# Multi-layer graph neural network over 3125 nodes and 50000 edges

A Trainium2 kernel in raw Bass, and a series of changes to it. Each change is traced through the code, then its result is given.

The kernel first turns the edge list into a matrix of edge counts, in 125 groups of 625 columns: the vector engine builds one-hot tiles, the tensor engine multiplies them into PSUM, the scalar engine casts each group to 8-bit floats in one of four staging slots, and the sync engine copies the slot into `counts`. A second pass under `many > 0` moves any count above 16 whole into an fp16 plane kept in DRAM and leaves zero in its 8-bit place. Layers 0 to 10 then run in seven chunks of node blocks, with matmuls and transposes on the tensor engine and normalisation, activations and high/low splits on the scalar and vector engines. Residual rows stream through two buffers by DMA. Everything is ordered by explicit counting semaphores, some of which are given a starting value by the sync engine.

## The inputs

The reference program's inputs, by name, type and shape:

~~~text
x: float32 [3125, 128]
src: int32 [50000]
dst: int32 [50000]
L0_gnn_W_self0: float32 [128, 128]
L0_gnn_b0: float32 [128]
L0_gnn_W_neigh0: float32 [128, 128]
L0_gnn_W_self1: float32 [128, 128]
L0_gnn_b1: float32 [128]
L0_gnn_W_neigh1: float32 [128, 128]
L1_gnn_W: float32 [128, 128]
L1_gnn_b: float32 [128]
L1_gnn_Wres: float32 [128, 128]
L1_gnn_bres: float32 [128]
L2_gnn_W1: float32 [128, 128]
L2_gnn_b1: float32 [128]
L2_gnn_W2: float32 [128, 128]
L2_gnn_b2: float32 [128]
L2_gnn_W3: float32 [128, 128]
L2_gnn_b3: float32 [128]
L3_gnn_weight: float32 [128, 256]
L3_gnn_bias: float32 [128]
~~~

## The kernel

This version passes the check below. Parts that the changes do not touch are left out, as marked.

~~~python
from contextlib import ExitStack
import concourse.bass as bass
from concourse import mybir
ALU = mybir.AluOpType
ACT = mybir.ActivationFunctionType
AX = mybir.AxisListType
F32 = mybir.dt.float32
F16 = mybir.dt.float16
F8 = mybir.dt.float8e4
U8 = mybir.dt.uint8
I32 = mybir.dt.int32
NODES, D, EDGES = 3125, 128, 50000
B = 125
K = NODES // B
J = 25
G = NODES // J
GB = B // J
TILES = EDGES // B
EB = 4
ER = TILES // EB
GW = K * J
GSTEP = 1000
RING = 4
STAGE = 4
MANY = 16
CHUNKS = [4, 4, 4, 4, 3, 3, 3]
NC = len(CHUNKS)
FIRST = [sum(CHUNKS[:c]) for c in range(NC)]
LAST_LAYER = 10
LN_BOUND = 11.32
EPS = 1e-5
KIND = {0: "norm", 1: "relu", 2: "norm", 3: "tanh", 4: "tanh", 5: "tanh", 6: "tanh_norm",
        7: "relu", 8: "relu", 9: "norm", 10: "out"}
ROW_KINDS = ("norm", "tanh_norm", "out")
GCN = {3, 4, 5, 6, 7, 8, 9}
FIXED_SCALE = {1: 2.0 ** 11, 3: 2.0 ** 14, 4: 2.0 ** 13, 5: 2.0 ** 13, 6: 2.0 ** 13,
               7: 2.0 ** 11, 10: 2.0 ** 11}
WEIGHTS = ["L0_gnn_W_self0", "L0_gnn_W_neigh0", "L0_gnn_W_self1", "L0_gnn_W_neigh1", "L1_gnn_W",
           "L1_gnn_Wres", "L2_gnn_W1", "L2_gnn_W2", "L2_gnn_W3"]
COL_BIASES = ["L0_gnn_b0", "L1_gnn_b", "L1_gnn_bres", "L2_gnn_b1", "L2_gnn_b2"]
ROW_BIASES = {2: "L0_gnn_b1", 9: "L2_gnn_b3", 10: "L3_gnn_bias"}
RES_LAYERS = [0, 2, 6, 9, 10]
XT_LAYERS = {0, 2, 6, 9}
UT_LAYERS = {1, 2, 3, 4, 5, 6, 7, 8}
ACT_LAYERS = {1, 3, 4, 5, 6, 7, 8}
def number(layer, c):
    return layer * NC + c
def upto(q, layers):
    return sum(1 for i in range(q + 1) if i // NC in layers)
def stage_uses(j):
    return len(range(j, G, STAGE))
def blocks_upto(m):
    return m // NC * K + FIRST[m % NC] + CHUNKS[m % NC]
def stores_upto(m):
    return len(range(m, NC - 1, -2))
FIRST_TILE, COUNT, UPTO, BEFORE = range(4)
LIMITS = [(0, TILES - 1), (1, TILES), (1, TILES * G), (0, TILES * G)]
CONSTS = 10 + 2 * len(FIXED_SCALE)
class Count:
    def __init__(self):
        self.value = 0
    def add(self, by=1):
        self.value += by
        return self.value
def build(nc, t, out):
    ctx = ExitStack()
    with ctx:
        def sb(name, shape, dt=F32):
            return ctx.enter_context(nc.sbuf_tensor(name, shape, dt))
        def sem(name):
            return ctx.enter_context(nc.semaphore(name))
        counts_u8 = sb("counts", [128, G * GW], U8)
        counts = counts_u8[:, :].bitcast(F8).rearrange("p (g k j) -> p g k j", g=G, k=K)
        parts = sb("parts", [128, 2 * K * 2 * D], F16)
        parts_v = parts[:, :].rearrange("p (u k a f) -> p u k a f", u=2, k=K, a=2)
        xt = sb("xt", [128, NODES])
        ut = sb("ut", [128, NODES])
        yt = sb("yt", [128, NODES])
        inv_deg = sb("inv_deg", [128, NODES])
        dinv = sb("dinv", [128, NODES])
        xres = sb("xres", [128, 2, 4, D])
        many_blk = sb("many_blk", [128, GB * GW], F16)
        agg_sb = sb("agg_sb", [128, 4 * B])
        tmp = sb("tmp", [128, 4 * B])
        h = sb("h", [128, 4, D])
        ident = sb("ident", [128, 128])
        ones = sb("ones", [128, 128], F16)
        dinv_rows = sb("dinv_rows", [128, 2, K])
        scale = sb("scale", [128, LAST_LAYER + 1])
        unscale = sb("unscale", [128, LAST_LAYER + 1])
        stats = sb("stats", [128, 4, 6])
        mean_var = sb("mean_var", [128, 4, 2])
        std = sb("std", [128, 4])
        rstd = sb("rstd", [128, 4])
        shift = sb("shift", [128, 4])
        eps_col = sb("eps_col", [128, 1])
        one_col = sb("one_col", [128, 1])
        many_bias = sb("many_bias", [128, 1])
        wts = sb("wts", [128, 13, D])
        biases = sb("biases", [128, len(COL_BIASES)])
        brow = sb("brow", [128, D])
        table = sb("table", [1, G * 4], I32)
# ... lines 103 to 106 left out
        def lend(owner, n, dt, size):
            buf, at = pools[owner]
            pools[owner][1] = at + -(-n * size // 32) * 32
            assert pools[owner][1] <= buf.shape[1], owner
            return buf[:, at:at + n * size].bitcast(dt)
        key_cols = lend("ut", TILES, F32, 4)
        lo_cols = lend("ut", TILES, F32, 4)
# ... lines 114 to 117 left out
        over = lend("ut", G, F32, 4)
        staged_u8 = lend("ut", STAGE * GW, U8, 1)
        hot_key = lend("parts", RING * GW, F16, 2)
        junk = lend("parts", 2 * GW, F16, 2)
        many_f = lend("yt", GW, F32, 4)
        staged_many = sb("staged_many", [128, STAGE * GW], F16)
        src_i = lend("yt", EB * B, I32, 4)
        dst_i = lend("yt", EB * B, I32, 4)
# ... lines 126 to 146 left out
        ps = ctx.enter_context(nc.psum_tensor("ps", [128, 8, 512], F32))
# ... lines 148 to 153 left out
        many_dram = nc.dram_tensor("many_plane", (B, G * GW), F16, kind="Internal").ap()
        x_dram = nc.dram_tensor("x_stream", (NODES, D), F32, kind="Internal").ap()
        def in_dram(ap, c):
            return ap.rearrange("(k p) f -> p k f", p=B)[:, FIRST[c]:FIRST[c] + CHUNKS[c], :]
        w = {n: wts[:, i, :] for i, n in enumerate(
            ["s0", "n0", "s1", "n1", "W", "Wres", "W1", "W2", "W3", "negWW", "n3", "s3", "WT"])}
        NEIGH_W = {1: "n0", 2: "n1", 3: "W", 4: "W", 5: "W", 6: "W", 7: "W1", 8: "W2", 9: "W3", 10: "n3"}
        SELF_W = {1: "s0", 2: "s1", 3: "negWW", 4: "negWW", 5: "negWW", 6: "negWW", 10: "s3"}
        COL_BIAS = {1: 0, 3: 1, 4: 1, 5: 1, 6: 1, 7: 3, 8: 4}
# ... lines 163 to 169 left out
        group_out = sem("group_out")
        stored = [sem(f"stored{j}") for j in range(STAGE)]
        hots2, steps_done2, group_out2 = sem("hots2"), sem("steps_done2"), sem("group_out2")
        stored2 = [sem(f"stored2_{j}") for j in range(STAGE)]
        many_stored = [sem(f"many_stored{j}") for j in range(STAGE)]
        split2 = sem("split2")
        many_in, many_used = sem("many_in"), sem("many_used")
        flag_sum, flag_ps, flag_ok = sem("flag_sum"), sem("flag_ps"), sem("flag_ok")
        deg_sum, deg_used, sqrt_deg, dinv_ok = sem("deg_sum"), sem("deg_used"), sem("sqrt_deg"), sem("dinv_ok")
        drows_ps, drows_ok = sem("drows_ps"), sem("drows_ok")
        x_in = [sem("x_in0"), sem("x_in1")]
        x_biased = sem("x_biased")
        x_new = sem("x_new")
        x_out = [sem("x_out0"), sem("x_out1")]
        bias_in = sem("bias_in")
        agg_done = sem("agg_done")
        agg_normed = sem("agg_normed")
        dense_done = sem("dense_done")
        act_ok = sem("act_ok")
        x4_ok, rows_done = sem("x4_ok"), sem("rows_done")
        ut_ok, y_ok = sem("ut_ok"), sem("y_ok")
        var_ok, std_ok, shift_ok = sem("var_ok"), sem("std_ok"), sem("shift_ok")
        relu_ok, h_ok = sem("relu_ok"), sem("h_ok")
        turned, xt_ok = sem("turned"), sem("xt_ok")
        hi_ok, lo_ok = sem("hi_ok"), sem("lo_ok")
        block = ctx.enter_context(nc.Block())
        def cols(c):
            return slice(B * FIRST[c], B * (FIRST[c] + CHUNKS[c]))
        def width(c):
            return B * CHUNKS[c]
        def chunk_rows(bank, c):
            return bank[0:B, 0:CHUNKS[c] * D].rearrange("p (k f) -> p k f", f=D)
        def res_index(layer, c):
            return RES_LAYERS.index(layer) * NC + c
        def load_group(eng, g, *which):
            return [eng.value_load(table[0:1, bass.ds(g * 4 + i, 1)], min_val=LIMITS[i][0], max_val=LIMITS[i][1])
                    for i in which]
        def tile_column(cols, tile):
            tile = nc.s_assert_within(tile, 0, TILES - 1,
                                      skip_runtime_bounds_check_because="the table holds only such tiles")
            return cols[0:B, bass.ds(tile, 1)]
        def load_flag(eng):
            eng.wait_ge(flag_ok, 1)
            return eng.value_load(flag[0:1, 0:1], min_val=0, max_val=1)
        @block.sync
        def _(sp):
            sp.dma_start(src_i[0:ER], t["src"].rearrange("(r c) -> r c", r=ER)).then_inc(edges_in, 16)
            sp.dma_start(dst_i[0:ER], t["dst"].rearrange("(r c) -> r c", r=ER)).then_inc(edges_in, 16)
            sp.sem_inc(steps_done, RING)
            sp.sem_inc(group_out, 2)
            for i, n in enumerate(WEIGHTS):
                sp.dma_start(wts[:, i, :], t[n]).then_inc(weights_in, 16)
            sp.dma_start(w3raw, t["L3_gnn_weight"]).then_inc(weights_in, 16)
            for i, n in enumerate(COL_BIASES):
                sp.dma_start(biases[:, i:i + 1], t[n].rearrange("(f o) -> f o", o=1)).then_inc(weights_in, 16)
            for c in range(2):
                sp.dma_start(xres[0:B, c, 0:CHUNKS[c], :], in_dram(t["x"], c)).then_inc(x_in[c], 16)
            def to_counts(g, j, ready, done):
                sp.wait_ge(ready, g + 3)
                sp.dma_start(counts_u8[0:B, bass.ds(g * GW, GW)],
                             staged_u8[0:B, j * GW:(j + 1) * GW]).then_inc(done[j], 16)
            def to_many_dram(g, j):
                sp.dma_start(many_dram[0:B, bass.ds(g * GW, GW)],
                             staged_many[0:B, j * GW:(j + 1) * GW]).then_inc(many_stored[j], 16)
            with sp.Fori(0, G // STAGE) as r:
                for j in range(STAGE):
                    to_counts(r * STAGE + j, j, group_out, stored)
            to_counts(G - 1, 0, group_out, stored)
            many = load_flag(sp)
            with sp.If(many > 0):
                sp.sem_inc(steps_done2, RING)
                sp.sem_inc(group_out2, 2)
                with sp.Fori(0, G // STAGE) as r:
                    for j in range(STAGE):
                        to_counts(r * STAGE + j, j, group_out2, stored2)
                        to_many_dram(r * STAGE + j, j)
                to_counts(G - 1, 0, group_out2, stored2)
                to_many_dram(G - 1, 0)
                for j in range(STAGE):
                    sp.wait_ge(many_stored[j], 16 * stage_uses(j))
            def load(layer, c):
                m = res_index(layer, c)
                if layer == 0:
                    sp.wait_ge(h_ok, m - 1)
                elif m - 2 < NC:
                    sp.wait_ge(h_ok, m - 1)
                else:
                    sp.wait_ge(x_out[m % 2], 16 * stores_upto(m - 2))
                if layer in (6, 9, 10):
                    sp.wait_ge(x_out[(m - NC) % 2], 16 * stores_upto(m - NC))
                source = t["x"] if layer in (0, 2) else x_dram
                sp.dma_start(xres[0:B, m % 2, 0:CHUNKS[c], :], in_dram(source, c)).then_inc(x_in[m % 2], 16)
            def store(layer, c):
                m = res_index(layer, c)
                sp.wait_ge(x_new, m + 1 - NC)
                if layer < LAST_LAYER:
                    sp.wait_ge(h_ok, m + 1)
                target = out if layer == LAST_LAYER else x_dram
                sp.dma_start(in_dram(target, c), xres[0:B, m % 2, 0:CHUNKS[c], :]).then_inc(x_out[m % 2], 16)
            order = [(l, c) for l in RES_LAYERS for c in range(NC)]
            for i in range(2, len(order) + 1):
                if i < len(order):
                    load(*order[i])
                if order[i - 1][0] >= 2:
                    store(*order[i - 1])
            last = res_index(LAST_LAYER, NC - 1)
            for m in (last - 1, last):
                sp.wait_ge(x_out[m % 2], 16 * stores_upto(m))
        @block.gpsimd
        def _(pool):
            any_type = dict(allow_small_or_imprecise_dtypes=True)
            pool.iota(iota_lo, pattern=[[1, 128]], base=0, channel_multiplier=0, **any_type).then_inc(consts, 1)
            pool.iota(pcol[:, :], pattern=[[1, 1]], base=0, channel_multiplier=1, **any_type).then_inc(consts, 1)
            pool.iota(tile_no.rearrange("p (b r) -> p b r", b=EB), pattern=[[1, EB], [EB, ER]], base=0,
                      channel_multiplier=0, **any_type).then_inc(consts, 1)
            pool.iota(iota_key, pattern=[[1, GW]], base=0, channel_multiplier=0, **any_type).then_inc(consts, 1)
            pool.iota(group_base, pattern=[[GSTEP, G]], base=0, channel_multiplier=0, **any_type).then_inc(consts, 1)
            pool.memset(ones[:, :], 1.0).then_inc(consts, 1)
            pool.memset(ones_f[:, :], 1.0).then_inc(consts, 1)
            pool.memset(eps_col[:, :], EPS).then_inc(consts, 1)
            pool.memset(one_col[:, :], 1.0).then_inc(consts, 1)
            pool.memset(many_bias[:, :], -float(MANY)).then_inc(consts, 1)
            for i, (layer, s) in enumerate(FIXED_SCALE.items()):
# ... lines 293 to 296 left out
            def many_blocks(c):
                with pool.If(many > 0):
                    for b in range(FIRST[c], FIRST[c] + CHUNKS[c]):
                        n = blocks_read.add()
                        if n == 1:
                            for j in range(STAGE):
                                pool.wait_ge(many_stored[j], 16 * stage_uses(j))
                        else:
                            pool.wait_ge(many_used, K * min(n - 1, K) + 2 * K * max(n - 1 - K, 0))
                        pool.dma_start(many_blk[0:B, :], many_dram[:, b * GB * GW:(b + 1) * GB * GW]
                                       ).then_inc(many_in, 16)
# ... lines 308 to 330 left out
        def _(v):
# ... lines 332 to 336 left out
            def floor_div(target, value, by):
                v.tensor_scalar(target, value, 1.0 / by, -(0.5 - 0.5 / by), ALU.mult, ALU.add).then_inc(vec, 1)
                v.wait_ge(vec, n.add())
                v.tensor_scalar(target, target, 12582912.0, None, ALU.add).then_inc(vec, 1)
                v.wait_ge(vec, n.add())
                v.tensor_scalar(target, target, -12582912.0, None, ALU.add).then_inc(vec, 1)
                v.wait_ge(vec, n.add())
# ... lines 344 to 365 left out
            v.wait_ge(vec, n.add(2 * EB))
            v.sem_inc(index_ok, 1)
            for i, (target, bank) in enumerate(((key_cols, 4), (lo_cols, 5))):
                v.wait_ge(setup_ps, i + 1)
# ... lines 370 to 394 left out
            v.tensor_copy(table[0:1, :].rearrange("o (g i) -> o i g", i=4),
                          ps[0:1, 4, 0:4 * G].rearrange("o (i g) -> o i g", i=4)).then_inc(table_ok, 1)
            v.wait_ge(weights_in, 16 * (len(WEIGHTS) + 1 + len(COL_BIASES)))
            def absolute(target, source):
                v.scalar_tensor_tensor(out=target, in0=source, scalar=-1.0, in1=source,
                                       op0=ALU.mult, op1=ALU.max).then_inc(vec, 1)
# ... lines 401 to 405 left out
            v.wait_ge(vec, n.add(7))
            v.sem_inc(index_ok, 1)
            v.wait_ge(setup_ps, 5)
            v.tensor_copy(wts[:, 10:13, :], ps[:, 5, 0:3 * D].rearrange("p (i f) -> p i f", i=3)).then_inc(vec, 1)
            v.wait_ge(vec, n.add())
            v.wait_ge(setup_ps, 6)
            v.scalar_tensor_tensor(out=bound[:, 3:5], in0=ps[:, 6, 0:2], scalar=LN_BOUND, in1=bound[:, 0:2],
                                   op0=ALU.mult, op1=ALU.add).then_inc(vec, 1)
            v.wait_ge(vec, n.add())
            v.sem_inc(index_ok, 1)
            v.wait_ge(setup_ps, 7)
            v.tensor_scalar(w["negWW"], ps[:, 4, 0:D], -1.0, None, ALU.mult).then_inc(vec, 1)
            v.tensor_tensor(bound[:, 5:6], ps[:, 7, 0:1], bound[:, 2:3], ALU.add).then_inc(vec, 1)
            v.wait_ge(vec, n.add(2))
            v.tensor_scalar(bound[:, 3:6], bound[:, 3:6], 1e-20, 3e38, ALU.max, ALU.min).then_inc(vec, 1)
            v.wait_ge(vec, n.add())
            v.tensor_scalar(bits[:, 0:3], bound[:, 3:6].bitcast(I32), 23, None,
                            ALU.logical_shift_right).then_inc(vec, 1)
            v.wait_ge(vec, n.add())
            v.tensor_scalar(bits[:, 3:6], bits[:, 0:3], -1.0, 268.0, ALU.mult, ALU.add).then_inc(vec, 1)
            v.tensor_scalar(bits[:, 0:3], bits[:, 0:3], -14.0, None, ALU.add).then_inc(vec, 1)
            v.wait_ge(vec, n.add(2))
            v.tensor_scalar(bits[:, 0:6], bits[:, 0:6], 23, None, ALU.logical_shift_left).then_inc(vec, 1)
            v.wait_ge(vec, n.add())
            for i, layer in enumerate((2, 8, 9)):
                v.tensor_copy(scale[:, layer:layer + 1], bits[:, 3 + i:4 + i].bitcast(F32)).then_inc(vec, 1)
                v.tensor_copy(unscale[:, layer:layer + 1], bits[:, i:i + 1].bitcast(F32)).then_inc(vec, 1)
            v.wait_ge(vec, n.add(6))
            v.sem_inc(index_ok, 1)
            def one_hots(g, ready, done):
                first, tiles, before = load_group(v, g, FIRST_TILE, COUNT, BEFORE)
                with v.Fori(0, tiles) as i:
                    step = before + i
                    v.wait_ge(done, step + 1)
                    v.tensor_scalar(hot_src[0:B, bass.ds((step % RING) * 128, 128)], iota_lo[0:B],
                                    tile_column(lo_cols, first + i), None, ALU.is_equal)
                    v.tensor_scalar(hot_key[0:B, bass.ds((step % RING) * GW, GW)], iota_key[0:B],
                                    group_base[0:B, bass.ds(g, 1)], tile_column(key_cols, first + i),
                                    ALU.add, ALU.is_equal).then_inc(ready, 1)
            with v.Fori(0, G) as g:
                one_hots(g, hots, steps_done)
            v.wait_ge(group_out, G + 2)
            v.tensor_reduce(over_sum[0:B, :], over[0:B], AX.X, ALU.add).then_inc(flag_sum, 1)
            v.wait_ge(flag_ps, 1)
            v.tensor_scalar(flag[0:1, 0:1], ps[0:1, 4, 0:1], 0.0, None, ALU.is_gt).then_inc(flag_ok, 1)
            many = load_flag(v)
            def split_group(g, r, j):
                one_hots(g, hots2, steps_done2)
                upto_end, = load_group(v, g, UPTO)
                v.wait_ge(steps_done2, upto_end + RING)
                v.wait_ge(stored2[j], 16 * r)
                v.wait_ge(many_stored[j], 16 * r)
                got = flat[0:B, (j % 2) * 1024:(j % 2) * 1024 + GW]
                high = staged_many[0:B, j * GW:(j + 1) * GW]
                v.tensor_scalar(many_f[0:B], got, float(MANY), None, ALU.is_gt).then_inc(split2, 1)
                v.wait_ge(split2, g * 2 + 1)
                v.tensor_tensor(high, many_f[0:B], got, ALU.mult).then_inc(split2, 1)
                v.wait_ge(split2, g * 2 + 2)
                v.tensor_copy(many_f[0:B, 0:1], high[:, 0:1])
                v.tensor_tensor(staged_u8[0:B, j * GW:(j + 1) * GW].bitcast(F8), got, high,
                                ALU.subtract, saturate=False).then_inc(group_out2, 1)
            with v.If(many > 0):
                with v.Fori(0, G // STAGE) as r:
                    for j in range(STAGE):
                        split_group(r * STAGE + j, r, j)
                split_group(G - 1, G // STAGE, 0)
            def residual_rows(layer, c):
                return xres[0:B, res_index(layer, c) % 2, 0:CHUNKS[c], :]
            def norm(layer, c):
                q, m = number(layer, c), res_index(layer, c)
                xr = residual_rows(layer, c)
                if layer in ROW_BIASES:
                    v.wait_ge(x_biased, upto(q, ROW_BIASES))
                else:
                    v.wait_ge(x_in[m % 2], 16 * (m // 2 + 1))
                if layer > 0:
                    if layer == 6:
                        v.wait_ge(rows_done, c + 1)
                    else:
                        v.wait_ge(dense_done, q - NC + 1)
                    v.tensor_tensor(xr, chunk_rows(rows_ps, c), xr, ALU.add).then_inc(x_new, 1)
                    if layer == LAST_LAYER:
                        return
                    v.wait_ge(x_new, m - NC + 1)
                nb = CHUNKS[c]
                for k in range(nb):
                    v.bn_stats(stats[0:B, k, :], xr[:, k, :]).then_inc(vec, 1)
                v.wait_ge(vec, n.add(nb))
                for k in range(nb):
                    v.bn_aggr(mean_var[0:B, k, :], stats[0:B, k, :]).then_inc(var_ok, 1)
                v.wait_ge(var_ok, blocks_upto(m))
                v.wait_ge(std_ok, m + 1)
                v.reciprocal(rstd[0:B, 0:nb], std[0:B, 0:nb]).then_inc(vec, 1)
                v.wait_ge(vec, n.add())
                v.scalar_tensor_tensor(out=shift[0:B, 0:nb], in0=mean_var[0:B, 0:nb, 0], scalar=-1.0,
                                       in1=rstd[0:B, 0:nb], op0=ALU.mult, op1=ALU.mult).then_inc(shift_ok, 1)
            def low_part_rows(layer, c):
                q = number(layer, c)
                v.wait_ge(hi_ok, q + 1)
                if layer in (2, 6):
                    for k in range(CHUNKS[c]):
                        ins = v.scalar_tensor_tensor(
                            out=parts_v[0:B, layer % 2, FIRST[c] + k, 1, :], in0=h[0:B, k, :],
                            scalar=dinv_rows[0:B, layer // 6, FIRST[c] + k:FIRST[c] + k + 1],
                            in1=parts_v[0:B, layer % 2, FIRST[c] + k, 0, :], op0=ALU.mult, op1=ALU.subtract)
                    ins.then_inc(lo_ok, 1)
                else:
                    blk = slice(FIRST[c], FIRST[c] + CHUNKS[c])
                    v.scalar_tensor_tensor(
                        out=parts_v[0:B, layer % 2, blk, 1, :], in0=h[0:B, 0:CHUNKS[c], :],
                        scalar=FIXED_SCALE[layer + 1], in1=parts_v[0:B, layer % 2, blk, 0, :],
                        op0=ALU.mult, op1=ALU.subtract).then_inc(lo_ok, 1)
            for c in range(NC):
# ... lines 519 to 556 left out
                    v.wait_ge(y_ok, c + 1)
                v.tensor_tensor(s, s, yt[:, i], ALU.subtract).then_inc(vec, 1)
                v.wait_ge(vec, n.add())
                v.tensor_tensor(s, s, xt[:, i], ALU.subtract).then_inc(vec, 1)
                v.wait_ge(vec, n.add())
                v.tensor_tensor(yt[:, i], yt[:, i], s, ALU.add).then_inc(vec, 1)
                v.wait_ge(vec, n.add())
                done = x4_ok if layer == 6 else vec
                v.tensor_tensor(xt[:, i], xt[:, i], yt[:, i], ALU.add).then_inc(done, 1)
                if layer != 6:
                    v.wait_ge(vec, n.add())
            def scaled_input(layer, c):
                i = cols(c)
                nxt = layer + 1
                if KIND[layer] == "relu":
                    v.wait_ge(act_ok, upto(number(layer, c), ACT_LAYERS))
                if KIND[layer] in ROW_KINDS:
                    v.wait_ge(xt_ok, upto(number(layer, c), XT_LAYERS))
                if nxt in GCN:
                    v.scalar_tensor_tensor(out=ut[:, i], in0=xt[:, i], scalar=scale[:, nxt:nxt + 1],
                                           in1=dinv[:, i], op0=ALU.mult, op1=ALU.mult).then_inc(ut_ok, 1)
                else:
                    v.tensor_scalar(ut[:, i], xt[:, i], scale[:, nxt:nxt + 1], None, ALU.mult).then_inc(ut_ok, 1)
            def low_part_cols(layer, c):
                q = number(layer, c)
                blk = slice(FIRST[c], FIRST[c] + CHUNKS[c])
                v.wait_ge(hi_ok, q + 1)
                v.tensor_tensor(parts_v[0:B, layer % 2, blk, 1, :], chunk_rows(turn_ps[q % 2], c),
                                parts_v[0:B, layer % 2, blk, 0, :], ALU.subtract).then_inc(lo_ok, 1)
            for layer in range(1, LAST_LAYER + 1):
                for c in range(NC):
                    normalise(layer, c)
                    if KIND[layer] in ("tanh", "tanh_norm"):
                        advance(layer, c)
                    if KIND[layer] in ROW_KINDS:
                        norm(layer, c)
                        if layer < LAST_LAYER:
                            low_part_rows(layer, c)
                        if layer in UT_LAYERS:
                            scaled_input(layer, c)
                    else:
                        scaled_input(layer, c)
                        low_part_cols(layer, c)
        @block.scalar
        def _(act):
            act.wait_ge(table_ok, 1)
            act.wait_ge(consts, CONSTS)
            def take_group(g, r, j):
                upto_end, = load_group(act, g, UPTO)
                act.wait_ge(steps_done, upto_end + RING)
                act.wait_ge(stored[j], 16 * r)
                got = flat[0:B, (j % 2) * 1024:(j % 2) * 1024 + GW]
                act.wait_ge(group_out, g + 1)
                act.activation(junk[0:B, (j % 2) * GW:(j % 2 + 1) * GW], got, ACT.Relu, bias=many_bias[0:B],
                               accum_out=over[0:B, bass.ds(g, 1)])
                act.activation(staged_u8[0:B, j * GW:(j + 1) * GW].bitcast(F8), got, ACT.Copy,
                               saturate=False).then_inc(group_out, 1)
            with act.Fori(0, G // STAGE) as r:
                for j in range(STAGE):
                    take_group(r * STAGE + j, r, j)
            take_group(G - 1, G // STAGE, 0)
            def norm(layer, c):
                q, m, nb = number(layer, c), res_index(layer, c), CHUNKS[c]
                act.wait_ge(var_ok, blocks_upto(m))
                act.activation(std[0:B, 0:nb], mean_var[0:B, 0:nb, 1], ACT.Sqrt,
                               bias=eps_col[0:B]).then_inc(std_ok, 1)
                if m > 0:
                    before = number(RES_LAYERS[(m - 1) // NC], (m - 1) % NC)
                    act.wait_ge(turned, before + 1)
                    act.wait_ge(lo_ok, before + 1)
                act.wait_ge(shift_ok, m + 1)
                done = relu_ok if layer == 2 else h_ok
                for k in range(nb):
                    ins = act.activation(h[0:B, k, :], xres[0:B, m % 2, k, :], ACT.Relu,
                                         bias=shift[0:B, k:k + 1], scale=rstd[0:B, k:k + 1])
                ins.then_inc(done, 1)
                if layer == 2:
                    act.wait_ge(relu_ok, c + 1)
                    act.activation(h[0:B, 0:nb, :], h[0:B, 0:nb, :], ACT.Tanh).then_inc(h_ok, 1)
                act.wait_ge(h_ok, m + 1)
                if layer in (2, 6):
                    act.wait_ge(drows_ok, 2)
                    for k in range(nb):
                        ins = act.activation(parts_v[0:B, layer % 2, FIRST[c] + k, 0, :], h[0:B, k, :], ACT.Copy,
                                             scale=dinv_rows[0:B, layer // 6, FIRST[c] + k:FIRST[c] + k + 1])
                    ins.then_inc(hi_ok, 1)
                else:
                    act.activation(parts_v[0:B, layer % 2, FIRST[c]:FIRST[c] + nb, 0, :], h[0:B, 0:nb, :],
                                   ACT.Copy, scale=FIXED_SCALE[layer + 1]).then_inc(hi_ok, 1)
                act.wait_ge(turned, q + 1)
                act.activation(xt[:, cols(c)], turn_ps[q % 2][:, 0:width(c)], ACT.Copy).then_inc(xt_ok, 1)
            for c in range(NC):
                norm(0, c)
                act.wait_ge(deg_used, c + 1)
                act.activation(dinv[:, cols(c)], deg_ps[c % 2][:, 0:width(c)], ACT.Sqrt,
                               bias=one_col[:, :]).then_inc(sqrt_deg, 1)
            act.wait_ge(index_ok, 6)
            for layer in range(1, LAST_LAYER):
                for c in range(NC):
                    q = number(layer, c)
                    if layer in COL_BIAS:
# ... lines 658 to 669 left out
        def _(pe):
# ... lines 671 to 683 left out
            ins.then_inc(setup_ps, 1)
            pe.wait_ge(weights_in, 16 * (len(WEIGHTS) + 1 + len(COL_BIASES)))
            pe.wait_ge(index_ok, 4)
            for i, source in enumerate((w3raw[:, 0:D], w3raw[:, D:2 * D], w["W"])):
# ... lines 688 to 701 left out
                def step(s, first):
                    pe.wait_ge(ready, s + 1)
                    for at, size in ((0, 512), (512, GW - 512)):
                        ins = pe.matmul(flat[:, bass.ds((g % 2) * 1024 + at, size)],
                                        hot_src[0:B, bass.ds((s % RING) * 128, 128)],
                                        hot_key[0:B, bass.ds((s % RING) * GW + at, size)],
                                        start=first, stop=True, skip_group_check=True)
                    ins.then_inc(done, 1)
# ... lines 710 to 718 left out
            with pe.If(many > 0):
                with pe.Fori(0, G) as g:
                    histogram(g, hots2, steps_done2, group_out2)
                pe.wait_ge(group_out2, G + 2)
                for j in range(STAGE):
                    pe.wait_ge(stored2[j], 16 * stage_uses(j))
            pe.wait_ge(group_out, G + 2)
            for j in range(STAGE):
                pe.wait_ge(stored[j], 16 * stage_uses(j))
            blocks_read = Count()
            def many_plane(bank, c, layer):
# ... lines 730 to 744 left out
            def chunk_counts(k, c):
                return counts[0:B, GB * FIRST[c]:GB * (FIRST[c] + CHUNKS[c]), k, :]
            def by_group(bank, c):
                return bank[:, 0:width(c)].rearrange("p (g j) -> p g j", j=J)
            def turn(layer, c):
                q = number(layer, c)
# ... lines 751 to 809 left out
            def free_rows_bank(layer, c):
                m = res_index(layer, c)
                if m > NC:
                    pe.wait_ge(x_new, m - NC)
            def state_rows(layer, c):
                pe.wait_ge(x4_ok, c + 1)
                free_rows_bank(layer, c)
                for k in range(CHUNKS[c]):
                    at = B * (FIRST[c] + k)
                    ins = pe.transpose(rows_ps[0:B, k * D:(k + 1) * D], xt[:, at:at + B], ident[:, :])
                ins.then_inc(rows_done, 1)
            SLOTS = {"relu": {5: dense, 17: turn}, "tanh": {5: dense, 18: turn},
# ... lines 822 to 843 left out
            dense(LAST_LAYER, NC - 1)
    return nc
_INS = ["x", "src", "dst"] + WEIGHTS + COL_BIASES + list(ROW_BIASES.values()) + ["L3_gnn_weight"]
def kernel(**inputs):
# ... lines 848 to 853 left out
    for name in _INS:
        a = _np.ascontiguousarray(inputs[name])
        arrays[f"in_{name}"] = a
        tensors[name] = nc.dram_tensor(f"in_{name}", a.shape, _mybir.dt.from_np(a.dtype),
                                       kind="ExternalInput").ap()
    out = nc.dram_tensor("out", (NODES, D), F32, kind="ExternalOutput").ap()
    build(nc, tensors, out)
    r = _run(nc, [arrays], core_ids=[0])
    return r.results[0]["out"]
~~~

## The check

Each version is built for the chip and then run in the instruction-level simulator with its race detector on. The run must end, and the outputs must be finite and agree with the reference within bounds. A version can fail by a data race (a PSUM bank conflict among them), a semaphore race, a deadlock, NaN or inf, wrong values, a read of memory that it has not written, or a refusal by the build. The simulator fills memory that was never written with NaN and refuses most reads of bytes that still belong to an earlier tile.

## Change 1, to the kernel above

This one passes the check and is taken as given; a later change starts from it.

~~~diff
--- before.py
+++ after.py
@@ -239,6 +239,9 @@
             with sp.If(many > 0):
                 sp.sem_inc(steps_done2, RING)
                 sp.sem_inc(group_out2, 2)
+                for j in range(STAGE):
+                    sp.sem_inc(stored2[j], 16)
+                    sp.sem_inc(many_stored[j], 16)
                 with sp.Fori(0, G // STAGE) as r:
                     for j in range(STAGE):
                         to_counts(r * STAGE + j, j, group_out2, stored2)
@@ -453,8 +456,8 @@
                 one_hots(g, hots2, steps_done2)
                 upto_end, = load_group(v, g, UPTO)
                 v.wait_ge(steps_done2, upto_end + RING)
-                v.wait_ge(stored2[j], 16 * r)
-                v.wait_ge(many_stored[j], 16 * r)
+                v.wait_ge(stored2[j], 16 * r + 16)
+                v.wait_ge(many_stored[j], 16 * r + 16)
                 got = flat[0:B, (j % 2) * 1024:(j % 2) * 1024 + GW]
                 high = staged_many[0:B, j * GW:(j + 1) * GW]
                 v.tensor_scalar(many_f[0:B], got, float(MANY), None, ALU.is_gt).then_inc(split2, 1)
~~~

## Change 2, on top of change 1

~~~diff
--- before.py
+++ after.py
@@ -48,7 +48,7 @@
 def upto(q, layers):
     return sum(1 for i in range(q + 1) if i // NC in layers)
 def stage_uses(j):
-    return len(range(j, G, STAGE))
+    return len(range(j, G, STAGE)) + 1
 def blocks_upto(m):
     return m // NC * K + FIRST[m % NC] + CHUNKS[m % NC]
 def stores_upto(m):
@@ -217,6 +217,8 @@
             sp.dma_start(dst_i[0:ER], t["dst"].rearrange("(r c) -> r c", r=ER)).then_inc(edges_in, 16)
             sp.sem_inc(steps_done, RING)
             sp.sem_inc(group_out, 2)
+            for j in range(STAGE):
+                sp.sem_inc(stored[j], 16)
             for i, n in enumerate(WEIGHTS):
                 sp.dma_start(wts[:, i, :], t[n]).then_inc(weights_in, 16)
             sp.dma_start(w3raw, t["L3_gnn_weight"]).then_inc(weights_in, 16)
@@ -468,6 +470,8 @@
                 v.tensor_tensor(staged_u8[0:B, j * GW:(j + 1) * GW].bitcast(F8), got, high,
                                 ALU.subtract, saturate=False).then_inc(group_out2, 1)
             with v.If(many > 0):
+                for j in range(STAGE):
+                    v.wait_ge(stored[j], 16 * stage_uses(j))
                 with v.Fori(0, G // STAGE) as r:
                     for j in range(STAGE):
                         split_group(r * STAGE + j, r, j)
@@ -607,7 +611,7 @@
             def take_group(g, r, j):
                 upto_end, = load_group(act, g, UPTO)
                 act.wait_ge(steps_done, upto_end + RING)
-                act.wait_ge(stored[j], 16 * r)
+                act.wait_ge(stored[j], 16 * r + 16)
                 got = flat[0:B, (j % 2) * 1024:(j % 2) * 1024 + GW]
                 act.wait_ge(group_out, g + 1)
                 act.activation(junk[0:B, (j % 2) * GW:(j % 2 + 1) * GW], got, ACT.Relu, bias=many_bias[0:B],
~~~

The first pass's `stored[j]` also starts at 16, `take_group` waits for 16 more, `stage_uses` returns one more, and the vector engine waits on `stored` before its second pass. Two things are to be checked: whether every wait for `16 * stage_uses(j)` is both reachable and equal to all of slot `j`'s DMAs, and whether `staged_u8` is overwritten only after the DMAs reading it have landed.

`stored[j]` is raised by `sp.sem_inc(stored[j], 16)` and by 16 for each `to_counts` DMA. Slot 0 carries groups 0, 4, up to 124, which is 32 DMAs and a total of 16 + 512 = 528. Slots 1 to 3 carry 31 each, a total of 512. `stage_uses` returns 33 and 32, so every wait on `stored` for `16 * stage_uses(j)` asks for exactly 528 or 512. Under `many > 0`, `stored2[j]` and `many_stored[j]` also start at 16 and gain 16 per group, so their closing waits equal the same totals.

`take_group` overwrites slot `j` at use `r` once `stored[j]` holds 16 * r + 16, the start plus all `r` earlier DMAs. This use's own DMA cannot fill that count early, because `to_counts` waits for its `group_out` increment. The Trainium skill's DMA page states that the full 16 means all data landed.

`split_group` runs only after the vector engine has seen 528 and 512 on `stored`, so the first pass's DMAs are done. Its `16 * r + 16` waits then cover the second pass's earlier DMAs.

Verdict: it passes the check.

Result: the version passed the check.

## Change 3, on top of change 2

~~~diff
--- before.py
+++ after.py
@@ -48,7 +48,7 @@
 def upto(q, layers):
     return sum(1 for i in range(q + 1) if i // NC in layers)
 def stage_uses(j):
-    return len(range(j, G, STAGE)) + 1
+    return len(range(j, G, STAGE))
 def blocks_upto(m):
     return m // NC * K + FIRST[m % NC] + CHUNKS[m % NC]
 def stores_upto(m):
~~~

`stage_uses` goes back to the plain number of groups per staging slot, while `stored`, `stored2` and `many_stored` still receive their starting 16. Two things are to be checked: whether the tensor engine's waits on `stored` and `stored2` cover the last DMA into `counts` from each slot, and whether the waits on `many_stored` cover the last write to `many_dram` before the pool engine reads it.

In the first pass `stored[0]` starts at 16 and gains 32 DMAs of 16, ending at 528; `stored[1]` to `stored[3]` gain 31 and end at 512. `stage_uses` returns 32 and 31, so the tensor engine waits for 512 and 496. `take_group` asks for the same at most: 512 on slot 0 at r = 31, and 496 on the others at r = 30. The vector engine's wait under `many > 0` uses the same short totals. The last increment of each slot, for groups 124, 121, 122 and 123, is therefore observed by no engine, and the program ends with four unordered semaphore increments. `chunk_counts` for chunk 6 spans groups 110 to 124, whose last DMAs the waits on `stored` no longer cover.

`stored2` and `many_stored` likewise end at 528 and 512 against waits for 512 and 496, so the pool engine's waits on `many_stored` do not cover the last writes to `many_dram`. That second fault needs `many > 0`, while the one on `stored` stands on every path.

Verdict: it fails with a semaphore race.

Result: the version failed with a semaphore race.

~~~text
SemaphoreRace: The program ends on core 0 but no engine of the core is ordered after these semaphore increments. Wait for each on core 0 before the program ends (a plain Pool drain also waits for Pool's own DMAs):
  semaphore $110 stored0: SP (I-123) (incremented it to 528)
  semaphore $111 stored1: SP (I-101) (incremented it to 512)
  semaphore $112 stored2: SP (I-111) (incremented it to 512)
  semaphore $113 stored3: SP (I-119) (incremented it to 512)
~~~

## Change 4, to the kernel above

~~~diff
--- before.py
+++ after.py
@@ -604,7 +604,7 @@
             def take_group(g, r, j):
                 upto_end, = load_group(act, g, UPTO)
                 act.wait_ge(steps_done, upto_end + RING)
-                act.wait_ge(stored[j], 16 * r)
+                act.wait_ge(stored[j], 16 * r + 16)
                 got = flat[0:B, (j % 2) * 1024:(j % 2) * 1024 + GW]
                 act.wait_ge(group_out, g + 1)
                 act.activation(junk[0:B, (j % 2) * GW:(j % 2 + 1) * GW], got, ACT.Relu, bias=many_bias[0:B],
~~~

`take_group` now waits for `stored[j]` to reach `16 * r + 16` instead of `16 * r` before it works on a group. Two things are to be checked: whether `stored[j]` can reach 16 before the scalar engine has staged slot `j` for the first time, and whether `to_counts` can issue the DMA that each later wait needs, given its own wait on `group_out`.

For group 0 `take_group` runs with r = 0 and j = 0, so the scalar engine waits for `stored[0]` to reach 16. That semaphore is raised by `.then_inc(done[j], 16)` on the DMA in `to_counts`, and the first such DMA follows `sp.wait_ge(ready, g + 3)`, which is `group_out` at 3. `group_out` holds 2 from `sp.sem_inc(group_out, 2)`. The increment to 3 comes from the Copy activation at the end of `take_group`, behind the wait. So the scalar engine needs `stored[0]` at 16, the sync engine needs `group_out` at 3, and each is held by the other with 0 and 2 on the semaphores.

Later uses have the same shape. Use `r` asks for r + 1 DMAs out of slot `j`, but DMA r + 1 carries the group this use is about to stage, and `g + 3` is reached only once that group is staged.

`group_out` stays at 2, so the tensor and vector engines' waits for `G + 2`, which is 127, cannot be met either. `flag_ok` is never raised, and every engine stands still.

Verdict: it deadlocks.

Result: the version deadlocked.

~~~text
DeadlockException: Deadlock detected!
simulate(): machine quiescent with 5 timeline(s) still parked — deadlock:
  Core 0: ACT waits for SP, SP waits for ACT.
  The program has branches, so an instruction said to be still to come may never run.
  Core 0: ACT is stuck at I-3605 (RegisterAlu, just before kernel.py:610): stored0 (Sem110) is 0 and must be >= 16. SP I-87 (DMACopy, kernel.py:229) would add 16, but comes 1 instruction after I-17773, where SP is stuck; 1 more instruction would add to it.
  Core 0: SP is stuck at I-17773 (FusedRegOps, just before kernel.py:229): group_out (Sem109) is 2 and must be >= 3. ACT I-3614 (Activation, kernel.py:612) would add 1, but comes 4 instructions after I-3605, where ACT is stuck; 4 more instructions would add to it.
[cut]
~~~
